# A change to a kernel

A Trainium2 kernel in raw Bass. Each change is traced through the code before it is run; then its result is given, and at the end why.

## The inputs

From the reference program:

~~~python
kernel_name = 'mk_sandwich_d2_jaxref_r8_a6d8a6'
~~~

The reference program's inputs, by name, type and shape:

~~~text
L0_attn_x: float32 [2, 512, 512]
L0_attn_wq: float32 [512, 512]
L0_attn_wk: float32 [512, 512]
L0_attn_wv: float32 [512, 512]
L0_attn_wo: float32 [512, 512]
L0_ffn_gate_w: float32 [1376, 512]
L0_ffn_up_w: float32 [1376, 512]
L0_ffn_down_w: float32 [512, 1376]
L0_ffn_gate_a: float32 [16, 512]
L0_ffn_gate_b: float32 [1376, 16]
L0_ffn_up_a: float32 [16, 512]
L0_ffn_up_b: float32 [1376, 16]
L0_ffn_down_a: float32 [16, 1376]
L0_ffn_down_b: float32 [512, 16]
L1_attn_Win: float32 [64, 512]
L1_attn_bin: float32 [64]
L1_attn_ln1_w: float32 [4, 64]
L1_attn_ln1_b: float32 [4, 64]
L1_attn_phz_re: float32 [4, 64]
L1_attn_phz_im: float32 [4, 64]
L1_attn_lc_re: float32 [4, 64]
L1_attn_lc_im: float32 [4, 64]
L1_attn_sc_lin: float32 [4, 64]
L1_attn_ln2_w: float32 [4, 64]
L1_attn_ln2_b: float32 [4, 64]
L1_attn_W1: float32 [4, 256, 64]
L1_attn_b1: float32 [4, 256]
L1_attn_W2: float32 [4, 64, 256]
L1_attn_b2: float32 [4, 64]
L1_attn_lnl_w: float32 [64]
L1_attn_lnl_b: float32 [64]
L1_attn_Wout: float32 [512, 64]
L1_attn_bout: float32 [512]
L1_ffn_w1: int32 [5504, 64]
L1_ffn_s1: float32 [11008]
L1_ffn_w2: int32 [5504, 64]
L1_ffn_s2: float32 [11008]
L1_ffn_w3: int32 [5504, 64]
L1_ffn_s3: float32 [11008]
~~~

## The kernel

This version passes the check below. Parts that the changes do not touch are left out, as marked.

~~~python
from collections import defaultdict
from contextlib import ExitStack
import concourse.bass as bass
from concourse import mybir
F32 = mybir.dt.float32
F32R = mybir.dt.float32r
BF16 = mybir.dt.bfloat16
I32 = mybir.dt.int32
ALU = mybir.AluOpType
ACT = mybir.ActivationFunctionType
AX_X = mybir.AxisListType.X
P = 128
B, S, D = 2, 512, 512
N = B * S
NT = N // P
TB = S // P
KD = D // P
H, HD = 32, 16
NPAIR = H // 2
F = 1376
HT = [(k * P, min(P, F - k * P)) for k in range((F + P - 1) // P)]
GROUPS = [(0, 4), (4, 8), (8, 11)]
RING = 5
STAGED = 6
CHUNKS = ((0, 4, 1, 5), (2, 6, 3, 7))
ORD = CHUNKS[0] + CHUNKS[1]
PROBS = 6
RANK = 16
GROUP4 = 64
C = 64
DEPTH, DFF = 4, 256
EPS = 1e-5
HALF = S // 2
TURN_LOW, TURN_HIGH = 32, 16
def sandwich(nc, a, out):
    es = ExitStack()
    sems = {}
    def sem(name):
        if name not in sems:
            sems[name] = es.enter_context(nc.semaphore(name))
        return sems[name]
    def sb(ctx, name, shape, dt=F32):
        return ctx.enter_context(nc.sbuf_tensor(name, shape, dt))
    with es:
        psum = es.enter_context(nc.psum_tensor("psum", [P, 8, 512], F32))
        bank = [psum[:, i, :] for i in range(8)]
        PAIRS = [(b, p) for b in range(B) for p in range(NPAIR)]
        x = sb(es, "x", [P, NT, D])
        xt_hi = sb(es, "xt_hi", [P, KD, N], F32R)
# ... lines 50 to 54 left out
        ident = sb(es, "ident", [P, P])
        ident16 = sb(es, "ident16", [P, 2, P], BF16)
        causal16 = sb(es, "causal16", [P, 2, P], BF16)
# ... lines 58 to 63 left out
        shifts = sb(es, "shifts", [P, 5, 2], I32)
        low_rows = sb(es, "low_rows", [P, 3])
# ... lines 66 to 69 left out
            w_hi = sb(at, "w_hi", [P, 3, KD, D], F32R)
            w_lo = sb(at, "w_lo", [P, 3, KD, D], F32R)
            rope_c = sb(at, "rope_c", [P, 2, TB, HD])
            rope_s = sb(at, "rope_s", [P, 2, TB, HD])
# ... lines 74 to 155 left out
        ONE, TWO, TURN, FLIP, PV, PLACE, STACK, ALSO = range(8)
        FIRST_WO = [tau for tau in range(NT) if ORD[tau] < TB]
        THEN_WO = [tau for tau in range(NT) if ORD[tau] >= TB]
        NPR = len(PAIRS)
        NQ = NPR // 2
        PERIODS = []
        def first_wo(n, part):
            steps = (("o_turn", "o_hi", "o_lo"), ("wo",), ("y_wo",), ("y_stats", "y_rstd"), ("x_sum", "x_stats", "x_rstd"))[part]
            return [(ALSO, (what,) + (0,) * (part > 2) + (FIRST_WO[n],), 0) for what in steps]
# ... lines 165 to 187 left out
        RINGED = [e for e in PERIODS if e[0] in (ONE, TWO, FLIP)]
# ... lines 189 to 192 left out
        TWOS = [e for e in RINGED if e[0] == TWO]
        ring = {e: n % 3 if n < three_pairs else n % 2 for n, e in enumerate(RINGED)}
        EARLY = [("chan_in",), ("side_in", 0), ("side_in", 1)] + [("w_in", 1, 0, m, c) for m in range(STAGED // 3) for c in range(3)]
        EARLY += [e for what, e, _ in PERIODS if what == ALSO]
        def before_in_banks(e):
            n = RINGED.index(e)
            return next((RINGED[k] for k in range(n - 1, -1, -1) if ring[RINGED[k]] == ring[e]), None)
        def pair_of_banks(e):
            return psum[:, 2 * ring[e]:2 * ring[e] + 2, :]
        COMBOS = ((0, 0), (0, 1), (1, 0))
        ROPE_LAG = 3
        RAW = [w_raw[:, :, :], y[:, 0:KD, :], y[:, KD:2 * KD, :]]
        XT = (xt_hi, xt_lo)
        FIRST = 16
        slot_of = [n % 4 if n < FIRST else (n - FIRST) % PROBS for n in range(len(TWOS))]
        before_in_slot = [max((k for k in range(n) if slot_of[k] == slot_of[n]), default=None) for n in range(len(TWOS))]
        def probs_of(e):
            return probs[:, slot_of[nth[e]], :, :]
        def stacked(xt, g):
            if g < 4:
                return (q_first if xt is xt_hi else k_first)[:, g, :]
            return xt[:, 2 * (g // 4 % 2):2 * (g // 4 % 2) + 2, :].rearrange("p k n -> p (k n)")[:, g % 4 * S:(g % 4 + 1) * S]
        def q_stack(g):
            return stacked(xt_hi, g)
        def k_stack(g):
            return stacked(xt_lo, g)
        def turn_bank(g, i):
            return bank[6 + i if g == 1 else 6]
        def o_tile(tau, part):
            if tau in FIRST_WO:
                return XT[part][:, 0:2, :].rearrange("p k n -> p (k n)")[:, FIRST_WO.index(tau) * S:FIRST_WO.index(tau) * S + S].rearrange("p (k n) -> p k n", k=KD)
            return (o_hi, o_lo)[part][:, THEN_WO.index(tau) % 2, :, :]
        def o_bank(tau):
            return bank[4 if tau in FIRST_WO else 4 + THEN_WO.index(tau) % 2]
        def wo_bank(tau):
            return bank[5 if tau in FIRST_WO else THEN_WO.index(tau) % 2]
        def two_before(tau):
            n = THEN_WO.index(tau)
            return THEN_WO[n - 2] if n >= 2 else None
        def q_less_max(g):
            return w_hi[:, 1 + g % 4 // 2, 2 + g % 2, :]
        def turned_hi(G):
            return w_hi[:, 1 + G % 2, 0:2, :] if G else y[:, 0:2, :].bitcast(F32R)
        def turned_lo(G):
            return w_lo[:, 1 + G % 2, 0:2, :] if G else y[:, 2:4, :].bitcast(F32R)
        full13 = nc.dram_tensor("full13", (len(HT), 2, P, D), F32).ap()
        full2, merged_d = (nc.dram_tensor(name, (len(HT), P, D), F32).ap() for name in ("full2", "merged_d"))
        turned = nc.dram_tensor("turned", (2, 2, P, 4, S), F32).ap()
        PR, PI, LR, LI = 2, 3, 4, 5
        NM = len(HT)
        STEPS = [(s, ch, m) for s in (1, 3) for ch in range(2) for m in range(NM)]
        PRODUCTS = [(s, ch, m, g) for s, ch, m in STEPS for g in range(2)]
        TILES = [(s, ch, m, c) for s, ch, m in STEPS for c in range(3)]
        QUANT = [(m, c) for m in range(NM) for c in range(3)]
        GROUP_OF = [gq for gq, (m0, m1) in enumerate(GROUPS) for m in range(m0, m1)]
        def hid(m):
            return HT[m][1]
        def down_order(gq):
            ms = range(*GROUPS[gq])
            if gq < len(GROUPS) - 1:
                return [(j, m) for j in range(TB) for m in ms]
            return [(j, m) for j in range(2) for m in ms[:-1]] + [(j, ms[-1]) for j in range(2)] + [(j, m) for j in range(2, TB) for m in ms]
        def parts_of(s, part):
            items = [(k, i, j) for k in range(KD) for i, j in COMBOS] + ([None] if s == 1 else [])
            edge = (0, 5, 9, 13) if s == 1 else (0, 4, 8, 12)
            return items[edge[part]:edge[part + 1]]
        plan, todo = {}, {}
        def put(engine, us, *event, after=(), rank=1, lag=0.15):
            plan[event] = (engine, us, after, rank, lag)
        def xn_free(s, tau):
            if tau % TB >= 2 or s == 0:
                return ("xt", s, tau - 2)
            return ("xt", *((0, NT - 1), (2, TB - 1), (1, TB - 1), (1, NT - 1))[2 * s - 2 + tau // TB])
        def turned_tiles(s, ch):
            return [("xt_lo", s, TB * ch + j) for j in range(TB)]
        def xt_bank_free(s, tau):
            if s == 0:
                return [("xt_lo", 0, tau - 2)] if tau >= 2 else []
            if s == 2:
                return []
            if tau % TB >= 2:
                return [("xt_mix", 1, tau - 1)]
            return [("xt_lo", 2, j) for j in range(TB)] if tau >= TB else [("xt_lo", 0, NT - 2), ("merge", NM - 1), ("lora_x", 1)] if tau == 0 else [("xt_lo", 0, NT - 1)]
# ... lines 276 to 293 left out
        def norm(ch, n, k):
            source = (("h_zero", ch, k) if n == 0 else ("h_conv", ch, n - 1, k) if n % 2 else ("h_mlp", ch, n - 1, k))
            put("DVE", 1.25, "h_stats", ch, n, k, after=(source,), rank=0)
            put("POOL", 1.15, "h_rstd", ch, n, k, after=(("h_stats", ch, n, k),), rank=0)
            put("ACT", 0.65, "h_norm", ch, n, k, after=(("h_rstd", ch, n, k),), rank=0)
            put("PE", 0.3, "h_turn", ch, n, k, after=(("h_norm", ch, n, k),), rank=0)
# ... lines 300 to 334 left out
        def up_bank_free(ch, n, k):
            return [("gate", ch, n, 0, 1)] if k else [("gate", ch, n - 2, 1, 1)] if n > 2 else [("h_zero", ch, 1)]
        def wout_bank_free(tau):
            return {1: [("gate", tau // TB, 2 * DEPTH - 1, 1, 1)], 3: [("xt_lo", 2, tau - 3)]}.get(tau % TB, [])
        last_main = [None]
        def main(us, *event, after=()):
            put("PE", us, *event, after=[*after, last_main[0]], rank=2, lag=0.0)
            last_main[0] = event
        def last_down(s, ch, m):
            gq = GROUP_OF[m]
            return ("down", s, ch, gq) + down_order(gq)[-1]
# ... lines 346 to 369 left out
                    start = [("w_lo", s, ch, m, g), *turned_tiles(s - 1, ch), *free] if part == 0 else []
# ... lines 371 to 376 left out
        EVICT = ("part", "sum", "y_full")
# ... lines 378 to 397 left out
        def wo_product(n):
            tau = THEN_WO[n]
            main(2.9, "wo", tau, after=[("o_lo", tau)] + ([("y_wo", THEN_WO[n - 2])] if n >= 2 else []))
            put("ACT", 0.65, "y_wo", tau, after=(("wo", tau),), rank=0)
        def lora_tokens(ch):
            main(2.9, "lora_xa", ch, after=(("side_lo", 0), ("side_lo", 1), *turned_tiles(0, ch), ("merge", NM - 1 if ch else -1)))
            put("ACT", 0.65, "lora_xh", ch, after=(("lora_xa", ch),) + ((("gate_up", 1, 0, NM - 1, 1, 2),) if ch else ()), rank=0)
            put("DVE", 1.5, "lora_x", ch, after=(("lora_xh", ch),), rank=0)
        def ffn(s, ch):
            for m in range(NM):
                weights(s, ch, m)
                products(s, ch, m)
                for gq, (m0, m1) in enumerate(GROUPS):
                    if m == min(m1, NM - 1):
                        down(s, ch, gq)
            if s == 1 and ch == 0:
                lora_tokens(1)
            for j in range(TB):
                boundary(s, TB * ch + j, ("y_full", s, TB * ch + j))
# ... lines 417 to 442 left out
        for which, steps in (("p_low", 5), ("p_high", 4)):
# ... lines 444 to 477 left out
        URGENT = {('boundary', 0, 0): 9, ('boundary', 1, 0): 387, ('boundary', 1, 1): -19, ('boundary', 2, 0): 48, ('boundary', 2, 1): 43, ('boundary', 3, 0): -31,
# ... lines 479 to 522 left out
        FLOW = EARLY + [e for e in FLOW if e not in EARLY]
# ... lines 524 to 529 left out
        def after(engine, e, *producer):
            assert order_of[producer] < order_of[e], (e, producer)
            engine.wait_ge(sem(producer[0]), counted[producer])
        def kept(engine, m, c):
            q = QUANT.index((m, c))
            engine.wait_ge(sem(f"quant_out{q % 2}"), 16 * (q // 2 + 1))
        def evicted(engine, e, gq, s, tau):
            after(engine, e, EVICT[gq], s, tau)
        def xt_bank(s, tau):
            return wout_bank(tau) if s == 2 else bank[(5, 7)[min(tau % TB, 1)] if s else 6 + tau % 2]
        def wout_bank(tau):
            return bank[(5, 6, 7, 5)[tau % TB]]
        def turn_cols(k):
            return bank[5 + 2 * k][:, 256 * k:256 * k + P]
        def back_cols(k):
            return bank[5 + 2 * k][:, 256 * k + P:256 * k + 2 * P]
        def up_cols(k, f):
            return slice(256 * (1 - k) + f * P, 256 * (1 - k) + f * P + P)
        def steps_of(k):
            return slice(k * P, (k + 1) * P)
        def by_batch(tile, k):
            return tile[:, steps_of(k)].rearrange("p (b c) -> p b c", b=B)
        def store_turned(queue, G, j, part):
            block, ready = ((turned_hi(G), "block_hi"), (turned_lo(G), "block_split"))[part]
            queue.wait_ge(sem(ready), 2 * G + j if G else 1)
            for h in range(2):
                for copy in range(3):
                    if part == (copy == 2 - j):
                        row = 64 * h + HD * copy
                        queue.dma_start(turned[G % 2, j, row:row + HD].rearrange("r p n -> (r p) n"),
                                        block[64 * h:64 * h + 64, j, :].bitcast(F32)).then_inc(sem(f"turned_out{G % 2}"), 16)
        @block.sync
        def _(sp):
            for t in range(NT):
                sp.dma_start(x[:, t, :], a["x"][t * P:(t + 1) * P, :]).then_inc(sem(f"x_in{t}"), 16)
                if t == 0:
                    sp.dma_start(ident[:, :], a["ident"]).then_inc(sem("ident_in"), 16)
                elif t in (1, 3, 4):
                    j = (1, 3, 4).index(t)
                    sp.dma_start(RAW[j], a[("wq", "wk", "wv")[j]].rearrange("(k p) n -> p k n", p=P)).then_inc(sem(f"w_in{j}"), 16)
            for dst, name in ((rope_c[:, :, :, :], "rope_c"), (rope_s[:, :, :, :], "rope_s"), (ident16[:, :, :], "ident16"),
                              (causal16[:, :, :], "causal16"), (shifts[:, :, :], "shifts"), (low_rows[:, :], "low_rows")):
                sp.dma_start(dst, a[name]).then_inc(sem("consts_in"), 16)
            for half in range(2):
                for j in range(2):
                    for h in range(2):
                        sp.dma_start(turned[half, j, 64 * h + 3 * HD:64 * h + 64], a["stack_rows"][j]).then_inc(sem("stack_rows_in"), 16)
            for G in range(NPR // 4):
                if G >= 2:
                    sp.wait_ge(sem(f"stack_in{G % 2}"), 32 * (G // 2))
                if G == 3:
                    sp.wait_ge(sem("scores_t"), nth[TWO, 3, TB - 1] + 1)
                    sp.dma_start(RAW[2], a["wo"].rearrange("(k p) n -> p k n", p=P)).then_inc(sem("wo_in"), 16)
                for part in range(2):
                    for j in range(2 if G > 1 else 1):
                        store_turned(sp, G, j, part)
            def flow_step(e):
# ... lines 587 to 611 left out
                elif what == "d_keep":
                    m, n = i[0], hid(i[0])
                    after(sp, e, "merge", m)
                    sp.dma_start(merged_d[m, 0:n], raw[0:n, TILES.index((1, 0, m, 2)) % STAGED, :]).then_inc(sem(f"d_kept{m}"), 16)
                elif what == "q_in":
                    m, c = i
# ... lines 618 to 661 left out
        def _(pool):
            pool_steps = [0]
            def link(ins):
                pool_steps[0] += 1
                ins.then_inc(sem("pool_step"), 1)
                pool.wait_ge(sem("pool_step"), pool_steps[0])
            def inv_std(n, t, stats, done):
                pool.wait_ge(sem(stats), t + 1)
                link(nc.gpsimd.tensor_scalar(ve[:, n, t:t + 1], mv[:, n, t, 1:2], EPS, None, ALU.add))
                link(nc.gpsimd.tensor_tensor(rstd[:, n, t:t + 1], ve[:, n, t:t + 1], neghalf[:, 0:1], ALU.pow))
                nc.gpsimd.tensor_scalar(ve[:, 7, t:t + 1], mv[:, n, t, 0:1], rstd[:, n, t:t + 1], -1.0, ALU.mult, ALU.mult).then_inc(sem(done), 1)
            def load_stacks(G):
                pool.wait_ge(sem(f"turned_out{G % 2}"), 12 * 16 * (G // 2 + 1))
                if G == 0:
                    pool.wait_ge(sem("w_split"), 3)
                elif G <= 2:
                    pool.wait_ge(sem("proj"), 3 * NT)
                else:
                    pool.wait_ge(sem("scores_t"), nth[TWO, 4 * G - 5, TB - 1] + 1)
                for j, xt in enumerate(XT if G else (q_first, k_first)):
                    half = xt[:, 2 * (G % 2):2 * (G % 2) + 2, :] if G else xt[:, :, :]
                    nc.gpsimd.dma_start(half.rearrange("p k n -> p (k n)"),
                                        turned[G % 2, j].rearrange("r p n -> r (p n)")).then_inc(sem(f"stack_in{G % 2}"), 16)
            nc.gpsimd.memset(neghalf[:, :], -0.5).then_inc(sem("neghalf_set"), 1)
            nc.gpsimd.memset(v[:, :, :], 1.0).then_inc(sem("v_ones"), 1)
            pool.wait_ge(sem("neghalf_set"), 1)
            for t in range(NT + ROPE_LAG):
                if t < NT:
                    inv_std(0, t, "x_stats0", "x_rstd0")
                if t == NT + ROPE_LAG - 1:
                    pool.wait_ge(sem("stack_rows_in"), 8 * 16)
                    load_stacks(0)
                if t >= ROPE_LAG:
                    for j in range(2):
                        pool.wait_ge(sem("rotated"), 2 * (t - ROPE_LAG) + j + 1)
                        dst = qk[:, j, t - ROPE_LAG, :].rearrange("p (c r four) -> p c four r", c=KD, four=4)
                        cosine, sine = (rot[:, j, :].rearrange("p (c four r) -> p c four r", c=KD, four=4) for rot in (rot_c, rot_s))
                        nc.gpsimd.tensor_tensor(dst, cosine, sine, ALU.add).then_inc(sem("qk_ready"), 1)
            def split_wo(k):
                pool.wait_ge(sem("wo_in"), 16)
                nc.gpsimd.tensor_copy(w_hi[:, 0, k, :], RAW[2][:, k, :]).then_inc(sem("wo_hi"), 1)
                pool.wait_ge(sem("wo_hi"), k + 1)
                nc.gpsimd.tensor_tensor(w_lo[:, 0, k, :], RAW[2][:, k, :], w_hi[:, 0, k, :].bitcast(F32), ALU.subtract).then_inc(sem("wo_split"), 1)
            def flow_step(e):
                what, *i = e
                if what in ("y_rstd", "x_rstd"):
                    s, tau = i
                    n = 2 * s + 1 if what == "y_rstd" else 2 * s + 2
                    after(pool, e, what.replace("rstd", "stats"), s, tau)
                    link(nc.gpsimd.tensor_scalar(ve[:, n, tau:tau + 1], mv[:, n, tau, 1:2], EPS, None, ALU.add))
                    ins = nc.gpsimd.tensor_tensor(rstd[:, n, tau:tau + 1], ve[:, n, tau:tau + 1], neghalf[:, 0:1], ALU.pow)
                    if what == "x_rstd":
                        link(ins)
                        ins = nc.gpsimd.tensor_tensor(shift_x[:, tau:tau + 1], negmean[:, tau:tau + 1], rstd[:, n, tau:tau + 1], ALU.mult)
                    ins.then_inc(sem(what), 1)
                elif what == "w_lo":
                    s, ch, m, c = i
                    w, n, r = TILES.index((s, ch, m, c)), hid(m), STEPS.index((s, ch, m))
                    after(pool, e, "w_hi", s, ch, m, c)
                    src = raw[:, w % STAGED, :]
                    if c < 2:
                        src, hi, lo = src.rearrange("p (k h) -> p k h", k=KD)[:, :, 0:n], wgu_hi[:, (2 * r + c) % 4, :, 0:n], wgu_lo[:, (2 * r + c) % 4, :, 0:n]
                    else:
                        src, hi, lo = src[0:n], wd_hi[0:n, r % RING, :], wd_lo[0:n, r % RING, :]
                    nc.gpsimd.tensor_tensor(lo, src, hi.bitcast(F32), ALU.subtract).then_inc(sem("w_lo"), 1)
                elif what == "h_lo":
                    s, ch, m = i
                    n, r = hid(m), STEPS.index((s, ch, m))
                    after(pool, e, "h_hi", s, ch, m)
                    nc.gpsimd.tensor_tensor(h_lo[0:n, r % RING, :], hf[0:n, r % 2, :], h_hi[0:n, r % RING, :].bitcast(F32),
                                            ALU.subtract).then_inc(sem("h_lo"), 1)
                elif what == "offsets":
                    cols = slice(TB * i[0], TB * i[0] + TB)
                    after(pool, e, "y_rstd", 2, TB * i[0] + TB - 1)
                    terms = [off_tmp[:, k, cols] for k in range(3)]
                    for k in range(3):
                        ins = nc.gpsimd.tensor_tensor(terms[k], mv[:, 2 * k + 1, cols, 0], rstd[:, 2 * k + 1, cols], ALU.mult)
                    link(ins)
                    link(nc.gpsimd.tensor_tensor(off[:, cols], terms[0], terms[1], ALU.add))
                    nc.gpsimd.tensor_tensor(off[:, cols], off[:, cols], terms[2], ALU.add).then_inc(sem("offsets"), 1)
                elif what == "p_inv":
                    after(pool, e, "p_sq")
                    nc.gpsimd.tensor_tensor(pw[:, 1, :], pw[:, 0, :], neghalf[:, 0:4], ALU.pow).then_inc(sem("p_inv"), 1)
                elif what == "h_rstd":
                    after(pool, e, "h_stats", *i)
                    both = slice(B * i[2], B * i[2] + B)
                    link(nc.gpsimd.tensor_tensor(inv_dev[:, both], var_eps[:, both], neghalf[:, 0:B], ALU.pow))
                    nc.gpsimd.tensor_tensor(shift_h[:, both], less_mean[:, both], inv_dev[:, both], ALU.mult).then_inc(sem("h_rstd"), 1)
                elif what == "sin_in":
                    after(pool, e, "active", *i)
                    after(pool, e, "turns", i[1] // 2, 1)
                    steps = steps_of(i[2])
                    nc.gpsimd.tensor_tensor(sin_in[:, steps], active[:, steps], turns[:, i[1] // 2, 1, steps], ALU.mult).then_inc(sem("sin_in"), 1)
                elif what == "cos_out":
                    after(pool, e, "cos_scan", *i)
                    steps = steps_of(i[2])
                    nc.gpsimd.tensor_tensor(cos_in[:, steps], cos_out[:, steps], turns[:, i[1] // 2, 0, steps], ALU.mult).then_inc(sem("cos_out"), 1)
                elif what == "h_bias":
                    ch, n, k = i
                    after(pool, e, "h_conv", ch, n - 1, k)
                    nc.gpsimd.tensor_tensor(by_batch(hb, k), by_batch(ht, k), b2b[:, n // 2, :].unsqueeze(1).to_broadcast([P, B, C]), ALU.add).then_inc(sem("h_bias"), 1)
            for e in PERIODS:
# ... lines 764 to 769 left out
                elif e[0] == TWO:
                    pool.wait_ge(sem("exp"), nth[e] + 1)
                    diagonal = probs_of(e)[:, :, 0:P]
                    nc.gpsimd.affine_select(out=diagonal, in_=diagonal, pattern=[[0, 2], [1, P]], compare_op=ALU.is_ge, fill=0.0, base=0,
# ... lines 774 to 777 left out
        def _(act):
            def xt_tile(s, t):
                if 0 <= t < NT:
                    act.wait_ge(sem(f"xt_psum{s}"), t + 1)
                    nc.scalar.activation(xt_hi[:, :, t * P:(t + 1) * P], bank[6 + t % 2][:, :].rearrange("p (k n) -> p k n", k=KD),
                                         ACT.Copy).then_inc(sem(f"xt_hi{s}"), 1)
            def norm_x(t):
                act.wait_ge(sem("x_rstd0"), t + 1)
                if t >= 2:
                    act.wait_ge(sem("xt_psum0"), t - 1)
                nc.scalar.activation(xn[:, t % 2, :], x[:, t, :], ACT.Identity, bias=ve[:, 7, t:t + 1], scale=rstd[:, 0, t:t + 1]).then_inc(sem("xn0"), 1)
            norm_x(0)
            for t in range(NT + 2):
                if t + 1 < NT:
                    norm_x(t + 1)
                if t < NT:
                    xt_tile(0, t)
                if t < 3:
                    act.wait_ge(sem(f"w_in{t}"), 16)
                    nc.scalar.activation(w_hi[:, t, :, :], RAW[t], ACT.Copy).then_inc(sem("w_split_hi"), 1)
                if t == NT:
                    act.wait_ge(sem("block_psum"), 1)
                    nc.scalar.activation(turned_hi(0), psum[:, 6:8, :], ACT.Copy).then_inc(sem("block_hi"), 1)
                    store_turned(act, 0, 1, 0)
                    store_turned(act, 0, 1, 1)
                if t >= 2:
                    u = t - 2
                    if u == 0:
                        act.wait_ge(sem("v_ones"), 1)
                    act.wait_ge(sem("proj"), 3 * u + 3)
                    nc.scalar.activation(v[:, u, 0:H * (HD + 1)].rearrange("p (h d) -> p h d", h=H)[:, :, 0:HD],
                                         bank[(3 * u + 2) % 6][:, :].rearrange("p (h d) -> p h d", h=H), ACT.Copy).then_inc(sem("v_ready"), 1)
            nc.scalar.activation(ident_r[:, :], ident[:, :], ACT.Copy).then_inc(sem("ident_r"), 1)
            act.wait_ge(sem("qk_ready"), 2 * NT)
            def flow_step(e):
                what, *i = e
                if what == "o_hi":
                    tau = i[0]
                    after(act, e, "o_turn", tau)
                    if tau in FIRST_WO:
                        act.wait_ge(sem("scores_t"), nth[TWO, NPR - 5, TB - 1] + 1)
                    elif two_before(tau) is not None:
                        after(act, e, "wo", two_before(tau))
                    nc.scalar.activation(o_tile(tau, 0), o_bank(tau).rearrange("p (k n) -> p k n", k=KD), ACT.Copy).then_inc(sem("o_hi"), 1)
                elif what == "y_wo":
                    tau = i[0]
                    after(act, e, "wo", tau)
                    nc.scalar.activation(y[:, ORD[tau], :], wo_bank(tau), ACT.Copy).then_inc(sem("y_wo"), 1)
                elif what == "xn":
                    s, tau = i
# ... lines 828 to 842 left out
                elif what == "bout_hi":
                    act.wait_ge(sem("mixer_in"), 160)
                    nc.scalar.activation(one_rows[:, :], one_raw[:, :], ACT.Copy)
                    nc.scalar.activation(bout[:, :], bout_raw[:, :], ACT.Copy).then_inc(sem("bout_hi"), 1)
                elif what == "xt_hi":
                    s, tau = i
                    after(act, e, "xt", s, tau)
                    nc.scalar.activation(xt_hi[:, :, tau * P:(tau + 1) * P], xt_bank(s, tau).rearrange("p (k n) -> p k n", k=KD),
                                         ACT.Copy).then_inc(sem("xt_hi"), 1)
                elif what == "xt_mix":
                    s, tau = i
# ... lines 854 to 856 left out
                    nc.scalar.activation(xt_mix[:, tau % 2, :, :], xt_bank(s, tau).rearrange("p (k n) -> p k n", k=KD),
                                         ACT.Copy).then_inc(sem("xt_mix"), 1)
                elif what == "side_hi":
                    act.wait_ge(sem(f"side_in{i[0]}"), 16)
                    dst, src = ((lora_a_hi[:, :, :], a_raw[:, :, :]), (b_hi[:, :], b_raw[:, :]), (d_hi[:, :], d_raw[:, :]))[i[0]]
                    nc.scalar.activation(dst, src, ACT.Copy).then_inc(sem("side_hi"), 1)
                elif what == "lora_xh":
                    after(act, e, "lora_xa", i[0])
                    nc.scalar.activation(lora_x_hi[:, :], bank[5][:, :], ACT.Copy).then_inc(sem("lora_xh"), 1)
                elif what == "decay":
                    after(act, e, "p_abs")
                    nc.scalar.activation(pw[:, 3, :], pw[:, 2, :], ACT.Tanh).then_inc(sem("decay"), 1)
                elif what == "w_hi":
# ... lines 870 to 875 left out
                    if c < 2:
                        if r >= 2:
                            after(act, e, "gate_up", *STEPS[r - 2], c, 2)
                        nc.scalar.activation(wgu_hi[:, (2 * r + c) % 4, :, 0:n], src.rearrange("p (k h) -> p k h", k=KD)[:, :, 0:n],
                                             ACT.Copy).then_inc(sem("w_hi"), 1)
                    else:
                        if r >= RING:
                            after(act, e, *last_down(*STEPS[r - RING]))
                        else:
                            after(act, e, "wo", THEN_WO[-1])
                        nc.scalar.activation(wd_hi[0:n, r % RING, :], src[0:n], ACT.Copy).then_inc(sem("w_hi"), 1)
                elif what == "silu":
                    s, ch, m = i
# ... lines 889 to 893 left out
                elif what == "h_hi":
# ... lines 895 to 897 left out
                    if r >= RING:
                        after(act, e, *last_down(*STEPS[r - RING]))
                    nc.scalar.activation(h_hi[0:n, r % RING, :], hf[0:n, r % 2, :], ACT.Copy).then_inc(sem("h_hi"), 1)
                elif what == "part":
                    s, tau = i
                    after(act, e, "down", s, tau // TB, 0, tau % TB, GROUPS[0][1] - 1)
                    nc.scalar.activation(y[:, ORD[tau], :], bank[3 + tau % 2][:, :], ACT.Copy).then_inc(sem("part"), 1)
                elif what == "active":
                    ch, n, k = i
# ... lines 907 to 914 left out
            for e in PERIODS:
# ... lines 916 to 918 left out
                elif what == TURN:
                    act.wait_ge(sem("block_psum"), 2 * g + i)
                    if g >= 3:
                        act.wait_ge(sem(f"turned_out{g % 2}"), 12 * 16 * (g // 2))
                    nc.scalar.activation(turned_hi(g)[:, i, :], turn_bank(g, i)[:, :], ACT.Copy).then_inc(sem("block_hi"), 1)
                    if g == 1 and i == 1:
                        store_turned(act, 1, 1, 0)
# ... lines 926 to 935 left out
                elif what == PLACE:
                    act.wait_ge(sem("placed"), g + 1)
                    nc.scalar.activation(q_less_max(g), bank[6][:, :], ACT.Copy).then_inc(sem("q_less_max"), 1)
                elif what == PV and i == TB - 1:
                    act.wait_ge(sem("pv"), TB * (g + 1))
                    if g >= 2:
                        act.wait_ge(sem("flipped"), g - 1)
                    nc.scalar.activation(heads_t[:, g % 2, :], bank[7][:, :], ACT.Copy).then_inc(sem("heads_t"), 1)
            for e in FLOW[len(EARLY):]:
                flow_step(e)
        @block.vector
        def _(dve):
            dve_steps = [0]
            def link(ins):
                dve_steps[0] += 1
                ins.then_inc(sem("dve_step"), 1)
                dve.wait_ge(sem("dve_step"), dve_steps[0])
            def stats(n, t, src, done):
                link(nc.vector.bn_stats(bnst[:, :], src))
                nc.vector.bn_aggr(mv[:, n, t, :], bnst[:, :]).then_inc(sem(done), 1)
                dve.wait_ge(sem(done), t + 1)
            def low_xt(s, t):
                dve.wait_ge(sem(f"xt_hi{s}"), t + 1)
                nc.vector.tensor_tensor(xt_lo[:, :, t * P:(t + 1) * P], bank[6 + t % 2][:, :].rearrange("p (k n) -> p k n", k=KD),
                                        xt_hi[:, :, t * P:(t + 1) * P].bitcast(F32), ALU.subtract).then_inc(sem(f"xt_ready{s}"), 1)
            def rope(t):
                for j in range(2):
                    u = 2 * t + j
                    dve.wait_ge(sem("proj"), 3 * t + j + 1)
                    if t:
                        dve.wait_ge(sem("qk_ready"), u - 1)
                    src = bank[(3 * t + j) % 6][:, :].rearrange("p (h d) -> p h d", h=H)
                    cs = rope_c[:, j, t % TB, :].unsqueeze(1).to_broadcast([P, H, HD])
                    nc.vector.tensor_tensor(rot_c[:, j, :].rearrange("p (h d) -> p h d", h=H), src, cs, ALU.mult)
                    src = bank[(3 * t + j) % 6][:, :].rearrange("p (h f two) -> p h f two", h=H, two=2)
                    dst = rot_s[:, j, :].rearrange("p (h f two) -> p h f two", h=H, two=2)
                    ss = rope_s[:, j, t % TB, :].rearrange("p (f two) -> p f two", two=2)
                    for e in range(2):
                        ins = nc.vector.tensor_tensor(dst[:, :, :, e], src[:, :, :, 1 - e],
                                                      ss[:, :, e].unsqueeze(1).to_broadcast([P, H, HD // 2]), ALU.mult)
                    ins.then_inc(sem("rotated"), 1)
            for t in range(NT + ROPE_LAG):
                if t < NT:
                    dve.wait_ge(sem(f"x_in{t}"), 16)
                    stats(0, t, x[:, t, :], "x_stats0")
                if 2 <= t <= NT + 1:
                    low_xt(0, t - 2)
                for j in {2: (0,), 3: (1, 2)}.get(t, ()):
                    dve.wait_ge(sem("w_split_hi"), j + 1)
                    nc.vector.tensor_tensor(w_lo[:, j, :, :], RAW[j], w_hi[:, j, :, :].bitcast(F32), ALU.subtract).then_inc(sem("w_split"), 1)
                if t == NT + 1:
                    dve.wait_ge(sem("block_hi"), 1)
                    nc.vector.tensor_tensor(turned_lo(0), psum[:, 6:8, :], turned_hi(0).bitcast(F32), ALU.subtract).then_inc(sem("block_split"), 1)
                if t >= ROPE_LAG:
                    if t == ROPE_LAG:
                        dve.wait_ge(sem("consts_in"), 6 * 16)
                    rope(t - ROPE_LAG)
            link(nc.vector.memset(max_row[:, :, :].bitcast(F32), 0.0))
            def flow_step(e):
                what, *i = e
                if what == "o_lo":
                    tau = i[0]
                    after(dve, e, "o_hi", tau)
                    nc.vector.tensor_tensor(o_tile(tau, 1), o_bank(tau).rearrange("p (k n) -> p k n", k=KD),
                                            o_tile(tau, 0).bitcast(F32), ALU.subtract).then_inc(sem("o_lo"), 1)
                elif what in ("y_stats", "x_stats"):
                    s, tau = i
# ... lines 1003 to 1036 left out
                elif what == "xt_lo":
                    s, tau = i
                    after(dve, e, "xt_hi", s, tau)
                    nc.vector.tensor_tensor(xt_lo[:, :, tau * P:(tau + 1) * P], xt_bank(s, tau).rearrange("p (k n) -> p k n", k=KD),
                                            xt_hi[:, :, tau * P:(tau + 1) * P].bitcast(F32), ALU.subtract).then_inc(sem("xt_lo"), 1)
                elif what == "side_lo":
                    after(dve, e, "side_hi", i[0])
# ... lines 1044 to 1217 left out
            for e in PERIODS:
# ... lines 1219 to 1221 left out
                elif what == TURN:
                    dve.wait_ge(sem("block_hi"), 2 * g + i)
                    nc.vector.tensor_tensor(turned_lo(g)[:, i, :], turn_bank(g, i)[:, :], turned_hi(g)[:, i, :].bitcast(F32),
                                            ALU.subtract).then_inc(sem("block_split"), 1)
                elif what == ONE:
                    dve.wait_ge(sem("scores"), nth[e] + 1)
                    nc.vector.tensor_reduce(negmax[:, g, i, :], pair_of_banks(e)[:, :, 0:(i + 1) * P], AX_X, ALU.max,
                                            negate=True).then_inc(sem("row_max"), 1)
                    if i == 0:
# ... lines 1231 to 1235 left out
                        nc.vector.tensor_tensor(rows[:, :, :, 3 * HD + 1], negmax[:, g, :, :], rows[:, :, :, 3 * HD].bitcast(F32),
                                                ALU.subtract).then_inc(sem("max_row"), 1)
                elif what == FLIP:
                    b, n = divmod(g, NPAIR // 2)
# ... lines 1240 to 1247 left out
            def complex_mul(dst, ac, as_, bc, bs, t1, t2):
                nc.vector.tensor_tensor(t1, ac, bc, ALU.mult)
                link(nc.vector.tensor_tensor(t2, as_, bs, ALU.mult))
                link(nc.vector.tensor_tensor(dst[0], t1, t2, ALU.subtract))
                nc.vector.tensor_tensor(t1, ac, bs, ALU.mult)
                link(nc.vector.tensor_tensor(t2, as_, bc, ALU.mult))
                return nc.vector.tensor_tensor(dst[1], t1, t2, ALU.add)
            def double(table, n):
                last_c, last_s = (table[:, c, :, n - 1:n].to_broadcast([P, DEPTH, n]) for c in range(2))
                return complex_mul([table[:, c, :, n:2 * n] for c in range(2)], table[:, 0, :, 0:n], table[:, 1, :, 0:n], last_c, last_s,
                                   turn_tmp[:, 0, :, 0:n], turn_tmp[:, 1, :, 0:n])
            grid = [P, TURN_HIGH // 2, TURN_LOW]
            def square(ap):
                return ap.rearrange("p (i j) -> p i j", j=TURN_LOW)
# ... lines 1262 to 1264 left out
        def _(pe):
            def xt_tile(s, t):
                if 0 <= t < NT:
                    pe.wait_ge(sem(f"xn{s}"), t + 1)
                    if t >= 2:
                        pe.wait_ge(sem(f"xt_ready{s}"), t - 1)
                    for k in range(KD):
                        ins = nc.tensor.transpose(bank[6 + t % 2][:, k * P:(k + 1) * P], xn[:, t % 2, k * P:(k + 1) * P], ident[:, :])
                    ins.then_inc(sem(f"xt_psum{s}"), 1)
            def split_product(dst, lhs, rhs, ks, start=True, stop=True):
                todo = [(k, i, j) for k in ks for i, j in COMBOS]
                for n, (k, i, j) in enumerate(todo):
                    ins = nc.tensor.matmul(dst, lhs(i, k), rhs(j, k), start=start and n == 0, stop=stop and n == len(todo) - 1)
                return ins
            def turn_block(g, j, dst):
                b, c = divmod(g, KD)
                for t in range(TB):
                    ins = nc.tensor.transpose(dst[:, t * P:(t + 1) * P], qk[:, j, TB * b + t, c * P:(c + 1) * P], ident[:, :])
                return ins
            pe.wait_ge(sem("ident_in"), 16)
            W = (w_hi, w_lo)
            for t in range(NT + 2):
                if t < NT:
                    xt_tile(0, t)
                if t >= 2:
                    u = t - 2
                    pe.wait_ge(sem("xt_ready0"), u + 1)
                    for j in range(3):
                        if u == 0:
                            pe.wait_ge(sem("w_split"), j + 1)
                        if u >= 2:
                            pe.wait_ge(sem("v_ready" if j == 2 else "rotated"), u - 1 if j == 2 else 2 * (u - 2) + j + 1)
                        split_product(bank[(3 * u + j) % 6][:, :], lambda i, k: XT[i][:, k, u * P:(u + 1) * P],
                                      lambda i, k: W[i][:, j, k, :], range(KD)).then_inc(sem("proj"), 1)
                    if u == NT - 3:
                        pe.wait_ge(sem("qk_ready"), 2 * TB)
                        pe.wait_ge(sem("xt_ready0"), NT)
                        for j in range(2):
                            ins = turn_block(0, j, bank[6 + j])
                        ins.then_inc(sem("block_psum"), 1)
            pe.wait_ge(sem("consts_in"), 6 * 16)
            pe.wait_ge(sem("v_ones"), 1)
            pe.wait_ge(sem("ident_r"), 1)
            pe.wait_ge(sem("block_split"), 1)
            def ring_free(e):
                before = before_in_banks(e)
                if before is None:
                    n = RINGED.index(e)
                    pe.wait_ge(sem("rotated"), 2 * NT - 2 + n)
                    pe.wait_ge(sem("v_ready"), NT - 1 + n // 2)
                else:
                    reader = {ONE: "row_max", TWO: "exp", FLIP: "o_ready"}[before[0]]
                    pe.wait_ge(sem(reader), nth[before] + 1)
            def masked(dst, lhs, rhs, diagonal):
                for h in range(2):
                    rows = slice(64 * h, 64 * h + 64)
                    nc.tensor.matmul(dst[:, h, :], lhs[rows, :], rhs[rows, :], start=True, stop=False)
                for half in range(2):
                    for h in range(2):
                        rows = slice(64 * h, 64 * h + 64)
                        ins = nc.tensor.matmul(dst[:, h, diagonal + 64 * half:diagonal + P], ident16[rows, half, :],
                                               causal16[rows, half, 64 * half:P], start=False, stop=half == 1)
                return ins
            halves, places = 1, 0
            def flow_step(e):
# ... lines 1330 to 1349 left out
                elif what == "wo":
# ... lines 1351 to 1358 left out
                    split_product(wo_bank(tau), lambda i, k: o_tile(tau, i)[:, k, :],
                                  lambda i, k: W[i][:, 0, k, :], range(KD)).then_inc(sem("wo"), 1)
                elif what == "xt":
                    s, tau = i
# ... lines 1363 to 1538 left out
def kernel(**inputs):
# ... lines 1540 to 1544 left out
    A = {k: np.asarray(w) for k, w in inputs.items()}
# ... lines 1546 to 1569 left out
    def tiles(w):
        w = np.concatenate([w[:, perm], np.zeros((len(HT) * P - F, D), w.dtype)], 0)
        return w.reshape(len(HT), P, KD, P).transpose(0, 3, 2, 1)
# ... lines 1573 to 1584 left out
    side[0:3 * RANK] = np.tile(np.concatenate([A["L0_ffn_down_a"], A["L0_ffn_down_b"].T[:, perm]], 1), (3, 1))
    arr["lora_d"] = side
    low = np.zeros((P, 3), f32)
# ... lines 1588 to 1591 left out
    def bytes_of(w, rows, cols):
        return np.concatenate([w, w], axis=1).reshape(rows, cols)
# ... lines 1594 to 1603 left out
        low = (F * e + np.arange(P)) % P >= GROUP4 if e < 4 else np.arange(P) * KD // GROUP4 % 2 == 1
# ... lines 1605 to 1625 left out
    for name, w in arr.items():
        w = np.ascontiguousarray(w)
        arrays["in_" + name] = w
        aps[name] = nc.dram_tensor("in_" + name, w.shape, _mybir.dt.from_np(w.dtype), kind="ExternalInput").ap()
    out = nc.dram_tensor("out", (N, D), F32, kind="ExternalOutput").ap()
# ... lines 1631 to 1636 left out
~~~

## The check

Each version is built for the chip and then run in the instruction-level simulator with its race detector on. The run must end, and the outputs must be finite and agree with the reference within bounds. A version can fail by a data race, a semaphore race, a deadlock, NaN or inf, wrong values, a read of memory that it has not written, or a refusal by the build. The simulator fills memory that was never written with NaN and refuses most reads of bytes that still belong to an earlier tile.

## Change 1, to the kernel above

~~~diff
--- before.py
+++ after.py
@@ -201,6 +201,7 @@
             return psum[:, 2 * ring[e]:2 * ring[e] + 2, :]
         COMBOS = ((0, 0), (0, 1), (1, 0))
         ROPE_LAG = 3
+        PROJ = [(u, j) for j in range(3) for u in range(2)] + [(u, j) for u in range(2, NT) for j in range(3)]
         RAW = [w_raw[:, :, :], y[:, 0:KD, :], y[:, KD:2 * KD, :]]
         XT = (xt_hi, xt_lo)
         FIRST = 16
@@ -560,15 +561,22 @@
                                         block[64 * h:64 * h + 64, j, :].bitcast(F32)).then_inc(sem(f"turned_out{G % 2}"), 16)
         @block.sync
         def _(sp):
-            for t in range(NT):
+            def load_x(t):
                 sp.dma_start(x[:, t, :], a["x"][t * P:(t + 1) * P, :]).then_inc(sem(f"x_in{t}"), 16)
-                if t == 0:
-                    sp.dma_start(ident[:, :], a["ident"]).then_inc(sem("ident_in"), 16)
-                elif t in (1, 3, 4):
-                    j = (1, 3, 4).index(t)
-                    sp.dma_start(RAW[j], a[("wq", "wk", "wv")[j]].rearrange("(k p) n -> p k n", p=P)).then_inc(sem(f"w_in{j}"), 16)
-            for dst, name in ((rope_c[:, :, :, :], "rope_c"), (rope_s[:, :, :, :], "rope_s"), (ident16[:, :, :], "ident16"),
-                              (causal16[:, :, :], "causal16"), (shifts[:, :, :], "shifts"), (low_rows[:, :], "low_rows")):
+            def load_w(j):
+                for k in range(KD):
+                    sp.dma_start(RAW[j][:, k, :], a[("wq", "wk", "wv")[j]][k * P:(k + 1) * P, :]).then_inc(sem(f"w_in{j}{k}"), 16)
+            load_x(0)
+            load_w(0)
+            load_x(1)
+            load_w(1)
+            for dst, name in ((rope_c[:, :, :, :], "rope_c"), (rope_s[:, :, :, :], "rope_s")):
+                sp.dma_start(dst, a[name]).then_inc(sem("rope_in"), 16)
+            load_w(2)
+            for t in range(2, NT):
+                load_x(t)
+            for dst, name in ((ident16[:, :, :], "ident16"), (causal16[:, :, :], "causal16"), (shifts[:, :, :], "shifts"),
+                              (low_rows[:, :], "low_rows")):
                 sp.dma_start(dst, a[name]).then_inc(sem("consts_in"), 16)
             for half in range(2):
                 for j in range(2):
@@ -673,9 +681,9 @@
             def load_stacks(G):
                 pool.wait_ge(sem(f"turned_out{G % 2}"), 12 * 16 * (G // 2 + 1))
                 if G == 0:
-                    pool.wait_ge(sem("w_split"), 3)
+                    pool.wait_ge(sem("w_split"), 3 * KD)
                 elif G <= 2:
-                    pool.wait_ge(sem("proj"), 3 * NT)
+                    pool.wait_ge(sem("proj"), len(PROJ))
                 else:
                     pool.wait_ge(sem("scores_t"), nth[TWO, 4 * G - 5, TB - 1] + 1)
                 for j, xt in enumerate(XT if G else (q_first, k_first)):
@@ -786,15 +794,28 @@
                 if t >= 2:
                     act.wait_ge(sem("xt_psum0"), t - 1)
                 nc.scalar.activation(xn[:, t % 2, :], x[:, t, :], ACT.Identity, bias=ve[:, 7, t:t + 1], scale=rstd[:, 0, t:t + 1]).then_inc(sem("xn0"), 1)
+            def high_w(j, k):
+                act.wait_ge(sem(f"w_in{j}{k}"), 16)
+                nc.scalar.activation(w_hi[:, j, k, :], RAW[j][:, k, :], ACT.Copy).then_inc(sem("w_split_hi"), 1)
+            act.dma_start(ident[:, :], a["ident"]).then_inc(sem("ident_in"), 16)
+            high_w(0, 0)
             norm_x(0)
-            for t in range(NT + 2):
+            high_w(0, 1)
+            high_w(0, 2)
+            xt_tile(0, 0)
+            high_w(0, 3)
+            norm_x(1)
+            high_w(1, 0)
+            high_w(1, 1)
+            xt_tile(0, 1)
+            for j, k in ((1, 2), (1, 3), (2, 0), (2, 1), (2, 2), (2, 3)):
+                high_w(j, k)
+            norm_x(2)
+            for t in range(2, NT + 2):
                 if t + 1 < NT:
                     norm_x(t + 1)
                 if t < NT:
                     xt_tile(0, t)
-                if t < 3:
-                    act.wait_ge(sem(f"w_in{t}"), 16)
-                    nc.scalar.activation(w_hi[:, t, :, :], RAW[t], ACT.Copy).then_inc(sem("w_split_hi"), 1)
                 if t == NT:
                     act.wait_ge(sem("block_psum"), 1)
                     nc.scalar.activation(turned_hi(0), psum[:, 6:8, :], ACT.Copy).then_inc(sem("block_hi"), 1)
@@ -804,9 +825,10 @@
                     u = t - 2
                     if u == 0:
                         act.wait_ge(sem("v_ones"), 1)
-                    act.wait_ge(sem("proj"), 3 * u + 3)
+                    act.wait_ge(sem("proj"), PROJ.index((u, 2)) + 1)
                     nc.scalar.activation(v[:, u, 0:H * (HD + 1)].rearrange("p (h d) -> p h d", h=H)[:, :, 0:HD],
                                          bank[(3 * u + 2) % 6][:, :].rearrange("p (h d) -> p h d", h=H), ACT.Copy).then_inc(sem("v_ready"), 1)
+            act.wait_ge(sem("ident_in"), 16)
             nc.scalar.activation(ident_r[:, :], ident[:, :], ACT.Copy).then_inc(sem("ident_r"), 1)
             act.wait_ge(sem("qk_ready"), 2 * NT)
             def flow_step(e):
@@ -961,7 +983,7 @@
             def rope(t):
                 for j in range(2):
                     u = 2 * t + j
-                    dve.wait_ge(sem("proj"), 3 * t + j + 1)
+                    dve.wait_ge(sem("proj"), PROJ.index((t, j)) + 1)
                     if t:
                         dve.wait_ge(sem("qk_ready"), u - 1)
                     src = bank[(3 * t + j) % 6][:, :].rearrange("p (h d) -> p h d", h=H)
@@ -974,22 +996,37 @@
                         ins = nc.vector.tensor_tensor(dst[:, :, :, e], src[:, :, :, 1 - e],
                                                       ss[:, :, e].unsqueeze(1).to_broadcast([P, H, HD // 2]), ALU.mult)
                     ins.then_inc(sem("rotated"), 1)
-            for t in range(NT + ROPE_LAG):
+            def stats_x(t):
+                dve.wait_ge(sem(f"x_in{t}"), 16)
+                stats(0, t, x[:, t, :], "x_stats0")
+            def low_w(j, k):
+                dve.wait_ge(sem("w_split_hi"), KD * j + k + 1)
+                nc.vector.tensor_tensor(w_lo[:, j, k, :], RAW[j][:, k, :], w_hi[:, j, k, :].bitcast(F32), ALU.subtract).then_inc(sem("w_split"), 1)
+            stats_x(0)
+            low_w(0, 0)
+            stats_x(1)
+            low_w(0, 1)
+            low_xt(0, 0)
+            for j, k in ((0, 2), (0, 3), (1, 0), (1, 1)):
+                low_w(j, k)
+            low_xt(0, 1)
+            low_w(1, 2)
+            low_w(1, 3)
+            stats_x(2)
+            for k in range(KD):
+                low_w(2, k)
+            for t in range(ROPE_LAG, NT + ROPE_LAG):
                 if t < NT:
-                    dve.wait_ge(sem(f"x_in{t}"), 16)
-                    stats(0, t, x[:, t, :], "x_stats0")
-                if 2 <= t <= NT + 1:
+                    stats_x(t)
+                if 4 <= t <= NT + 1:
                     low_xt(0, t - 2)
-                for j in {2: (0,), 3: (1, 2)}.get(t, ()):
-                    dve.wait_ge(sem("w_split_hi"), j + 1)
-                    nc.vector.tensor_tensor(w_lo[:, j, :, :], RAW[j], w_hi[:, j, :, :].bitcast(F32), ALU.subtract).then_inc(sem("w_split"), 1)
                 if t == NT + 1:
                     dve.wait_ge(sem("block_hi"), 1)
                     nc.vector.tensor_tensor(turned_lo(0), psum[:, 6:8, :], turned_hi(0).bitcast(F32), ALU.subtract).then_inc(sem("block_split"), 1)
-                if t >= ROPE_LAG:
-                    if t == ROPE_LAG:
-                        dve.wait_ge(sem("consts_in"), 6 * 16)
-                    rope(t - ROPE_LAG)
+                if t == ROPE_LAG:
+                    dve.wait_ge(sem("rope_in"), 2 * 16)
+                rope(t - ROPE_LAG)
+            dve.wait_ge(sem("consts_in"), 4 * 16)
             link(nc.vector.memset(max_row[:, :, :].bitcast(F32), 0.0))
             def flow_step(e):
                 what, *i = e
@@ -1283,26 +1320,53 @@
                 return ins
             pe.wait_ge(sem("ident_in"), 16)
             W = (w_hi, w_lo)
-            for t in range(NT + 2):
+            def project(u, j, ks=range(KD)):
+                if u:
+                    pe.wait_ge(sem("xt_ready0"), u + 1)
+                if u >= 2:
+                    pe.wait_ge(sem("v_ready" if j == 2 else "rotated"), u - 1 if j == 2 else 2 * (u - 2) + j + 1)
+                for k in ks:
+                    for i, low in COMBOS:
+                        if u == 0 and i == low == 0:
+                            pe.wait_ge(sem("w_split"), KD * j + k + 1)
+                            if j == k == 0:
+                                pe.wait_ge(sem("xt_hi0"), 1)
+                        elif u == 0 and i and k == 0:
+                            pe.wait_ge(sem("xt_ready0"), 1)
+                        ins = nc.tensor.matmul(bank[(3 * u + j) % 6][:, :], XT[i][:, k, u * P:(u + 1) * P], W[low][:, j, k, :],
+                                               start=k == 0 and i == low == 0, stop=k == KD - 1 and i == 1)
+                if ks[-1] == KD - 1:
+                    ins.then_inc(sem("proj"), 1)
+            def keep_busy(n):
+                for _ in range(n):
+                    nc.tensor.transpose(bank[5][:, 0:P], ident[:, :], ident[:, :])
+            keep_busy(12)
+            xt_tile(0, 0)
+            keep_busy(4)
+            project(0, 0, range(0, 3))
+            xt_tile(0, 1)
+            project(0, 0, range(3, KD))
+            project(1, 0)
+            project(0, 1)
+            project(1, 1)
+            xt_tile(0, 2)
+            project(0, 2)
+            project(1, 2)
+            xt_tile(0, 3)
+            for t in range(4, NT + 2):
                 if t < NT:
                     xt_tile(0, t)
-                if t >= 2:
+                if t >= 4:
                     u = t - 2
-                    pe.wait_ge(sem("xt_ready0"), u + 1)
                     for j in range(3):
-                        if u == 0:
-                            pe.wait_ge(sem("w_split"), j + 1)
-                        if u >= 2:
-                            pe.wait_ge(sem("v_ready" if j == 2 else "rotated"), u - 1 if j == 2 else 2 * (u - 2) + j + 1)
-                        split_product(bank[(3 * u + j) % 6][:, :], lambda i, k: XT[i][:, k, u * P:(u + 1) * P],
-                                      lambda i, k: W[i][:, j, k, :], range(KD)).then_inc(sem("proj"), 1)
+                        project(u, j)
                     if u == NT - 3:
                         pe.wait_ge(sem("qk_ready"), 2 * TB)
                         pe.wait_ge(sem("xt_ready0"), NT)
                         for j in range(2):
                             ins = turn_block(0, j, bank[6 + j])
                         ins.then_inc(sem("block_psum"), 1)
-            pe.wait_ge(sem("consts_in"), 6 * 16)
+            pe.wait_ge(sem("consts_in"), 4 * 16)
             pe.wait_ge(sem("v_ones"), 1)
             pe.wait_ge(sem("ident_r"), 1)
             pe.wait_ge(sem("block_split"), 1)
~~~

### Trace

1. The hunks, in order.
 - `PROJ`: a new completion order for the 24 projections.
 - SP: weights load in 12 pieces on `w_in{j}{k}`. Rope tables move to `rope_in`, and four constants stay on `consts_in`. The `ident` load leaves SP.
 - Pool: `load_stacks` waits become `3 * KD` and `len(PROJ)`.
 - ACT: it issues the `ident` DMA, `high_w(j, k)` splits by piece, the first trips are unrolled, the `proj` count goes through `PROJ`, and there is a new `ident_in` wait.
 - DVE: `rope` counts go through `PROJ`, `low_w(j, k)` and `stats_x` are unrolled, and there is a `rope_in` wait of 32 and a `consts_in` wait of 64.
 - PE: `project` with piecewise waits, `keep_busy` into bank 5, an unrolled head, and `consts_in` at 64.

2. `PROJ` against the PE order. The list is (0,0),(1,0),(0,1),(1,1),(0,2),(1,2),(2,0),(2,1),(2,2),... up to (7,2), 24 entries. PE finishes `project(0,0)` in its second call, then (1,0),(0,1),(1,1),(0,2),(1,2), then u=2..7 with j=0..2. Does the split call increment twice? `if ks[-1] == KD - 1`: range(0,3) ends at 2, so no increment; range(3,4) ends at 3, so one. The total is 24, matching `len(PROJ)` and the old `3 * NT`. The counts agree.

3. DMA semaphores. Each `w_in{j}{k}` has one DMA of 16 and a wait of 16. `rope_in` has two DMAs and waits for 32, the full sum. `consts_in` has ident16, causal16, shifts and low_rows, 64 in full. The Trainium skill's DMA page warns that an intermediate count on a shared semaphore says nothing about which data landed; both waits here are full totals. Rope tables are read only in DVE's `rope`, behind `rope_in`. Whether an omitted line waits on `consts_in` at 96 or uses `w_in0` cannot be seen; the printed users are all changed.

4. `ident`. Its readers in the printed lines are PE, behind `ident_in` 16, and the ACT copy to `ident_r`. Could ACT read before its own queued DMA lands? The new `act.wait_ge(sem("ident_in"), 16)` stands directly before the copy.

5. Weight split values. ACT emits `w_split_hi` in the order (0,0)..(0,3),(1,0)..(2,3), so piece (j,k) is number 4j+k+1. DVE waits for exactly `KD * j + k + 1`, and its `low_w` order is the same. PE waits on `w_split` with the same formula at the first combo of each k. Since DVE waited for the ACT copy, that covers both w_hi and w_lo. For u=1 there is no such wait, but (0,j) always precedes (1,j) on PE. `load_stacks(0)` needs 12, which is all pieces.

6. Activation operands for u=0. Combo (0,0), k=0, j=0 waits `xt_hi0` 1. Combo (1,0), k=0 waits `xt_ready0` 1 before reading xt_lo. The single xt_hi copy covers every k. For u=1, `xt_ready0` 2 follows DVE's wait on `xt_hi0` 2, so both parts are covered.

7. Does the head deadlock?
 - PE `xt_tile(0,0)` needs xn0=1: ACT `high_w(0,0)`, `norm_x(0)`, from DVE `stats_x(0)` and Pool.
 - `project(0,0)` k=0..2 needs w_split 3 and xt_ready0 1. DVE runs low_w(0,0), stats 1, low_w(0,1), low_xt(0), low_w(0,2). ACT supplies high_w(0,1), high_w(0,2), xt_tile(0), and none of these needs PE beyond its first transpose.
 - PE `xt_tile(0,1)` needs xn0=2, after ACT high_w(0,3) and stats 1. That holds.
 - `project(1,0)` needs xt_ready0 2: DVE has passed low_w(1,1), which needs w_split_hi 6, and ACT issues high_w(1,1) before xt_tile(1). PE's transpose 1 is already issued.
 - PE `xt_tile(0,2)` needs xn0=3: ACT finishes all high_w, then `norm_x(2)` with xt_psum0 at least 1 and stats 2. DVE reaches stats 2 after low_w(1,3), without PE.
 - `project(0,2)` needs w_split 12, next on DVE. Then ACT at t=2 does norm_x(3), with stats 3 preceding rope(0) on DVE, so `xt_tile(0,3)` gets xn0=4.

8. A middle trip. At t=4 PE `xt_tile(0,4)` needs xn0=5 and xt_ready0 3. ACT norm_x(4) at its t=3 needs stats 4. DVE reaches that after rope(0), which waits proj 1 and 3, both already produced. ACT's u=0 copy waits proj 5 and u=1 waits 6. DVE low_xt(2) then needs xt_hi0 3 from ACT t=2. rope(1) waits proj 2 and 4 and qk_ready 1 and 2; Pool at t=3 needs only stats 4 by count and rotated 2. From here `project(2,j)` waits rotated 1, 2 and v_ready 1. No cycle appears.

9. Last trips. At t=7, u=5, PE waits xt_ready0 8. DVE reaches low_xt(7) at t=9 after rope(5), whose products are issued before the wait. block_hi is awaited only after low_xt(7), and ACT has already done xt_tile(7). At t=9 u=7 wants rotated 11, 12 and v_ready 6; ACT at t=8 waits block_psum, which PE has issued by then. This closes.

10. PSUM. Do the `keep_busy` transposes disturb anything? They write bank 5, columns 0..127. Bank 5's next user is project(1,2), (3+2)%6=5, whose first matmul has start. Nobody reads bank 5 before proj 6. The PSUM page says PE writes land in issue order. Bank 0's group stays open across `xt_tile(0,1)`, which writes bank 7; a first_mm there clears only its own bank. k=3 resumes with start false, and stop falls on combo (1,0), so the sum is complete.

11. Bank reuse and pair conflicts. u=0 fills banks 0,1,2 and u=1 fills 3,4,5. rope(0) reads bank 0 after proj 1 while PE writes 3, and bank 1 after proj 3 while PE writes 4. Bank 2 is read after proj 5 while PE writes 5. project(2,0) into bank 0 waits rotated 1, and project(3,0) into bank 3 waits 3. Bank 6 tile 2 waits xt_ready0 1, and bank 7 tile 3 waits 2. xn slot 0 is rewritten by norm_x(2) after xt_psum0 1, and slot 1 by norm_x(3) after 2.

12. RAW aliases. RAW[1] and RAW[2] lie in y. turned_hi(0) overwrites y[:,0:2] after block_psum, and PE had waited w_split 12 long before. bnst is guarded by the wait at the end of `stats`. Semaphores grow by ten; the total cannot be formed from the printed lines.

13. The riskiest new access is PE reading piecewise w_hi/w_lo and tile 0 of xt, closed by `w_split` at `KD * j + k + 1` with `xt_hi0` and `xt_ready0`. No fault was found; what risk remains is in unseen users of renamed semaphores. The forecast is a pass.

Verdict before the run: it passes the check (chance of passing: 90 in 100).

### Result

The version passed the check. It also gave the right result on a Trainium2 chip.

## Why change 1 passed

A near version failed with a data race:

~~~text
RaceCondition: Single-core race (core 0)
WRITE(xt_hi) without proper synchronization with prior op READ(xt_hi) which is PE instruction #38, but this WRITE is only synchronized with PE instructions through #33.
Prior Instruction I-6366 :  PE Matmult out=[dt.float32@psum_set+1536:[[4096, 128], [1, 512]]] in=[dt.float32r@w_lo_set:[[6144, 128], [1, 512]], dt.float32r@xt_hi_set+128:[[4096, 128], [1, 128]]] start_tensor_calc=False stop_tensor_calc=False tile_size=(128, 128) tile_position=(0, 0) 
[cut]
~~~

From that version to this one:

~~~diff
--- before.py
+++ after.py
@@ -1322,4 +1322,6 @@
             W = (w_hi, w_lo)
             def project(u, j, ks=range(KD)):
+                if u:
+                    pe.wait_ge(sem("xt_ready0"), u + 1)
                 if u >= 2:
                     pe.wait_ge(sem("v_ready" if j == 2 else "rotated"), u - 1 if j == 2 else 2 * (u - 2) + j + 1)
@@ -1330,6 +1332,6 @@
                             if j == k == 0:
                                 pe.wait_ge(sem("xt_hi0"), 1)
-                        elif i and k == 0:
-                            pe.wait_ge(sem("xt_ready0"), u + 1)
+                        elif u == 0 and i and k == 0:
+                            pe.wait_ge(sem("xt_ready0"), 1)
                         ins = nc.tensor.matmul(bank[(3 * u + j) % 6][:, :], XT[i][:, k, u * P:(u + 1) * P], W[low][:, j, k, :],
                                                start=k == 0 and i == low == 0, stop=k == KD - 1 and i == 1)
@@ -1357,5 +1359,4 @@
                 if t >= 4:
                     u = t - 2
-                    pe.wait_ge(sem("xt_ready0"), u + 1)
                     for j in range(3):
                         project(u, j)
~~~

The easiest break is `project(1, 0)`. It runs straight after tile 0's first product, and its opening matmuls read tile 1 of `xt_hi`, which ACT's `xt_tile(0, 1)` writes. Passing PE's own transpose of that tile does not show that ACT has copied it out.

Here `if u: pe.wait_ge(sem("xt_ready0"), u + 1)` precedes every matmul of a later tile. DVE raises that count only after its own wait on `xt_hi0` at `t + 1`, so both the high and low parts are written. For u=0 the combos (0,0) and (0,1) read only the high part, behind `xt_hi0` 1. The low part is read at combo (1,0), behind `xt_ready0` 1.

The near version waited only in `elif i and k == 0`, the third combo. Its message names a READ of `xt_hi_set+128` with `w_lo_set` into `psum_set+1536`. That is u=1, j=0, k=0, combo (0,1), bank 3: the second matmul, before the wait. The unordered WRITE is likely ACT's copy of tile 1. For u>=2 the near version still had the loop's wait, so tile 1 was the exposed one.

The rule is in the message: a write by one engine and a read of the same bytes by another need proper synchronization between them, here a semaphore wait. The chip run of the passing version was right; the near version on a chip is not run.

The trace in hindsight. The forecast was right. Step 6 decided it: it placed `xt_ready0` 2 before the reads of tile 1 and traced it back to `xt_hi0` 2, exactly the order the near version lacks. Step 5 closed the piecewise weights with 4j+k+1. Steps 7 to 9 closed the cycles with counts that recount correctly. Step 3 left unseen users of the renamed semaphores open, and step 12 left the semaphore total open after correctly counting ten more; the pass settles both for this build.

To carry over. When a load-and-split prologue is cut into pieces and waits move inside the matmul loop, find the first matmul that reads each tile's high part and check that a wait covering the ACT copy stands before it, not only before the first read of the low part.
